# A change to a kernel

A Trainium2 kernel in raw Bass. Each change is traced through the code before it is run; then its result is given, and at the end why.

## The inputs

From the reference program:

~~~python
kernel_name = 'mk_early_fusion_d1_tok_img1024_r4_38bcdd'
~~~

The reference program's inputs, by name, type and shape:

~~~text
x: float32 [64, 3, 84, 84]
txt: float32 [64, 77, 256]
L0_tok_W: float32 [768, 256]
L0_attn_Wq: float32 [256, 256]
L0_attn_Wk: float32 [256, 256]
L0_attn_Wv: float32 [256, 256]
L0_attn_gq: float32 [16]
L0_attn_gk: float32 [16]
L0_attn_Wo: float32 [256, 256]
L0_attn_bo: float32 [256]
L0_attn_ln_w: float32 [256]
L0_attn_ln_b: float32 [256]
L0_ffn_Wg: float32 [256, 8]
L0_ffn_W1: float32 [8, 256, 1024]
L0_ffn_b1: float32 [8, 1024]
L0_ffn_W2: float32 [8, 1024, 256]
L0_ffn_b2: float32 [8, 256]
~~~

## The kernel

This version passes the check below. Parts that the changes do not touch are left out, as marked.

~~~python
from contextlib import ExitStack
import numpy as np
import concourse.bass as bass
from concourse import mybir
F32 = mybir.dt.float32
BF16 = mybir.dt.bfloat16
I32 = mybir.dt.int32
U32 = mybir.dt.uint32
ALU = mybir.AluOpType
ACT = mybir.ActivationFunctionType
AX = mybir.AxisListType
P = 128
B, C_IN, IMG, PATCH = 64, 3, 84, 16
GRID = IMG // PATCH
N_PATCH = GRID * GRID
N_TXT = 77
N = N_PATCH + N_TXT
D = 256
KC = D // P
FLAT = C_IN * PATCH * PATCH
FLATC = FLAT // P
TOKENS = B * N
HEADS, HD = 16, 16
THRESH, SHARP = 0.29514, 15.0
LN_EPS, NORM_EPS = 1e-05, 1e-12
E, F = 8, 1024
FC = F // P
CAP = 2 * 2 * TOKENS // E
PAIR = 2
SLOTS = B // PAIR
GROUP = 4
GB = GROUP * PAIR
BIAS_PARTS = 3
HALF = HEADS // 2
QKV = 2 * D + D + 2 * HEADS
# ... lines 36 to 38 left out
TILE, PARTS = 256, 2
# ... lines 40 to 43 left out
ROWS = 2 * TOKENS
# ... lines 45 to 47 left out
NQK, NV2, NV1, NR2, NCOLS = 0, 2 * PAIR * HEADS, 2 * PAIR * HEADS + PAIR, 2 * PAIR * HEADS + 2 * PAIR, 2 * PAIR * HEADS + 3 * PAIR
class Steps:
    def __init__(self, eng, sem, per_round=0):
        self.eng, self.sem, self.n, self.base, self.per_round = eng, sem, 0, 0, per_round
    def mark(self, ins):
        self.n += 1
        return ins.then_inc(self.sem, 1)
    def settle(self):
        self.eng.wait_ge(self.sem, self.base + self.n)
    def do(self, ins):
        self.mark(ins)
        self.settle()
# ... lines 60 to 64 left out
    at = steps.n if steps else 0
# ... lines 66 to 78 left out
    for (sem, _), value in zip(waits, values):
# ... lines 80 to 89 left out
        yield steps.mark(nc.vector.scalar_tensor_tensor(out=t, in0=t, scalar=-0.5, in1=x, op0=ALU.mult, op1=ALU.mult))
        last = nc.vector.scalar_tensor_tensor(out=y, in0=t, scalar=1.5, in1=y, op0=ALU.add, op1=ALU.mult)
        yield steps.mark(last) if n < NEWTON_ROUNDS - 1 else last.then_inc(done, 1)
def prepare_and_tokenise(nc, m, dram):
    DEPTH, LOADS = 4, -(-B * N_PATCH // P)
    width = lambda c: min(P, B * N_PATCH - P * c)
    with ExitStack() as ctx:
        sb = lambda n, s, d: ctx.enter_context(nc.sbuf_tensor(n, s, d))
        sem = lambda n: ctx.enter_context(nc.semaphore(n))
# ... lines 99 to 112 left out
        bias = sb("bias", [P, E * D // P], F32)
# ... lines 114 to 120 left out
        ps_tok = [ctx.enter_context(nc.psum_tensor(f"ps_tok{i}", [P, 512], F32)) for i in range(2)]
        ps_bias = ctx.enter_context(nc.psum_tensor("ps_bias", [P, 512], F32))
# ... lines 123 to 141 left out
        def load(eng, c):
            cols = width(c)
            eng.dma_start(pat[:, c % DEPTH].rearrange("p f n -> p (f n)")[:, 0:FLATC * cols],
                          dram["patches"][:, FLATC * P * c:FLATC * P * c + FLATC * cols]).then_inc(pat_in[c % DEPTH], 16)
# ... lines 146 to 219 left out
        def _(dve):
# ... lines 221 to 223 left out
            def split_biases():
                dve.wait_ge(w_in, 16 * 10)
                dve.wait_ge(consts_in, 16 * 2)
                for i in range(3):
                    rest = bias if i == 0 else bias_rest
                    ins = nc.vector.tensor_copy(bias_parts[:, i], rest[:])
# ... lines 230 to 295 left out
def plan_tiles(nc, m, st, small, large):
# ... lines 297 to 301 left out
    first, second, count, halves, full, begin, end, v_start, v_left, rest = [room(E) for _ in range(10)]
    whole_i = room(E).bitcast(I32)
    before = room(E * E).rearrange("p (a b) -> p a b", a=E)
# ... lines 305 to 322 left out
        st.do(v.scalar_tensor_tensor(out=v_start, in0=begin, scalar=float(-size), in1=v_start, op0=ALU.mult, op1=ALU.add))
        st.do(v.scalar_tensor_tensor(out=v_left, in0=begin, scalar=float(size), in1=v_left, op0=ALU.mult, op1=ALU.add))
# ... lines 325 to 343 left out
    st.do(v.tensor_tensor(full, end, begin, ALU.subtract))
    st.do(v.tensor_tensor(v_start, m.centre_e, first, ALU.subtract))
    st.do(v.tensor_copy(v_left, count))
    assign(slice(0, FULL), TILE)
    st.do(v.scalar_tensor_tensor(out=halves, in0=full, scalar=-2.0, in1=halves, op0=ALU.mult, op1=ALU.add))
    queue(halves)
    st.do(v.tensor_scalar(rest, full, float(TILE), None, ALU.mult))
    st.do(v.tensor_tensor(v_start, m.centre_e, first, ALU.subtract))
    st.do(v.tensor_tensor(v_start, v_start, rest, ALU.add))
    st.do(v.tensor_tensor(v_left, count, rest, ALU.subtract))
    assign(slice(FULL, TILES), P)
    st.do(v.tensor_tensor(start, start, rows, ALU.add))
    st.do(v.tensor_tensor(left, left, rows, ALU.subtract))
    for h in range(PARTS):
        st.do(v.tensor_tensor(m.valid[:, :, h], left, m.pos_p[:, h:h + 1].to_broadcast([P, TILES]), ALU.is_gt))
# ... lines 359 to 365 stand in the diff
    with ExitStack() as ctx:
# ... lines 367 to 373 stand in the diff
        inv = sb("inv", [P, 2, NCOLS], F32)
        inv_t = sb("inv_t", [P, NCOLS], F32)
# ... lines 376 to 387 stand in the diff
        gate_q = sb("gate_q", [P, PAIR, HEADS, HD], F32)
# ... lines 389 to 395 stand in the diff
        mask1 = sb("mask1", [P, GB, E], F32)
        mask2 = sb("mask2", [P, GB, E], F32)
        ex = sb("ex", [P, GB, E], F32)
        sg = sb("sg", [P, 2, GB, E], F32)
        top = sb("top", [P, GB, 8], F32)
        masks = sb("masks", [P, GB, 2, E], BF16)
# ... lines 402 to 405 left out
        sums = sb("sums", [P, 2 * E], F32)
        sig_bias = sb("sig_bias", [P, 1], F32)
        bT, bQK0, bQK1, bV, bKT, bC = [pb(n) for n in ("bT", "bQK0", "bQK1", "bV", "bKT", "bC")]
        bS = ctx.enter_context(nc.psum_tensor("bS", [P, 2, 512], F32))
        bQK = [bQK0, bQK1]
        xT_ps = bT[:, 0:PAIR * KC * N].rearrange("p (b k n) -> p b k n", b=PAIR, k=KC)
        qkT_ps = bKT[:, 0:2 * KC * N].rearrange("p (c n) -> p c n", c=2 * KC)
        lg_ps = bT[:, 4 * N:4 * N + PAIR * E]
# ... lines 414 to 425 stand in the diff
            return lambda lag, count: 0 <= s - lag < count
        def run(eng, slot):
            for s in range(TOTAL):
                slot(s, s % RING, known(s))
        def tok_of(s):
            v = dram["tok"].rearrange("(g b n) d -> g n b d", b=PAIR, n=N_PATCH)
            return v[bass.ds(s, 1)].rearrange("o n b d -> (o n) b d")
        def txt_of(s):
            v = dram["txt"].rearrange("(g b) n d -> g n b d", b=PAIR)
            return v[bass.ds(s, 1)].rearrange("o n b d -> (o n) b d")
        def rows_of(t, s):
            v = t[0:TOKENS, :].rearrange("(g b n) d -> g n b d", b=PAIR, n=N)
# ... lines 438 to 447 stand in the diff
                    if late(s, 1):
# ... lines 449 to 462 stand in the diff
        @block.tensor
        def _(pe):
            def transposes(src, done):
                for b in range(PAIR):
# ... lines 467 to 476 stand in the diff
                for kc in range(KC):
                    mm = nc.tensor.matmul(out, lhsT[:, b, kc, :], w[:, kc, cols], start=first and kc == 0, stop=kc == KC - 1, skip_group_check=not first)
                return mm
            def ranks():
                mk = masks[0:N].rearrange("n b c e -> n (b c e)")
                add = lambda out, lhs, rhs, first, last: nc.tensor.matmul(out, lhs, rhs, start=first, stop=last, skip_group_check=True)
# ... lines 483 to 485 left out
                for b in range(GB):
                    mm = add(count_ps, m.ones[0:N, :], mk[:, b * W:(b + 1) * W], b == 0, b == GB - 1)
                mm.then_inc(q["pos_done"], GROUP)
            def slot(s, k, ok):
                p, a, o, r = s - PROJ, s - ATT, s - OUT, s - ROUTE
                has_p, has_a, has_o, has_r = ok(PROJ, SLOTS), ok(ATT, SLOTS), ok(OUT, SLOTS), ok(ROUTE, SLOTS)
                def turn(b):
                    n = 2 * a + b
                    pe.wait_ge(q["qn_ready"], n + 1)
                    if b == 0 and k == PLACE_AT and ok(PLACE, SLOTS):
                        pe.wait_ge(q["pos_read"], s - 1 - ROUTE)
                    if late(n, 1):
                        pe.wait_ge(q["qkT_ready"], n)
                    for c in range(2 * KC):
                        mm = nc.tensor.transpose(qkT_ps[:, c, :], qn[0:N, b, c * P:(c + 1) * P], m.ident_f[0:N, 0:N])
                    mm.then_inc(q["qkT_done"], 1)
                def scores(pair, b, half):
                    n = 2 * pair + b
                    pe.wait_ge(q["qkT_ready"], n + 1)
                    if late(n, 1) or half:
                        pe.wait_ge(q["sig_ready"], 2 * n + half)
                    for c in range(KC):
                        for odd in range(2):
                            for u in range(2):
                                first = 2 * HD * (2 * half + u)
                                rows = slice(first, first + HD * (1 + odd))
                                mm = nc.tensor.matmul(bS[0:N, u, (2 * c + odd) * N:(2 * c + odd + 1) * N], qkT[rows, b, KC + c, :],
                                                      (odd_qT if odd else qkT)[rows, b, c, :], start=True, stop=True)
                    mm.then_inc(q["score_done"], 1)
                def collapse(pair, b):
                    n = 2 * pair + b
                    if b == 0:
                        pe.wait_ge(q["gate_q_ready"], pair + 1)
                    if late(n, 1):
                        pe.wait_ge(q["c_ready"], n)
                    for kc in range(KC):
                        mm = nc.tensor.matmul(bC[:, (2 + kc) * N:(3 + kc) * N], gate_q[0:N, b].rearrange("n h d -> n (h d)")[:, kc * P:(kc + 1) * P],
                                              m.ident_f[0:N, 0:N], start=True, stop=True, skip_group_check=True)
                    if b == 0:
                        pe.wait_ge(q["vgate_ready"], pair + 1)
                    pe.wait_ge(q["sig_ready"], 2 * n + 2)
                    for c in range(KC):
                        for odd in range(2):
                            for j in range(4):
                                mm = nc.tensor.matmul(bC[32 * j:32 * j + 32, c * N:(c + 1) * N], v_pad[0:N, b, 4 * c + j, odd:odd + 2, :].rearrange("n x d -> n (x d)"),
                                                      sig[0:N, b, j // 2, j % 2, 2 * c + odd, :], start=odd == 0, stop=odd == 1, skip_group_check=True)
                    mm.then_inc(q["col_done"], 1)
                def project_qk(b):
                    if b == 0:
                        pe.wait_ge(q["x1T_hi"], p + 1)
                        pe.wait_ge(q["x1T_lo"], p + 1)
# ... lines 537 to 586 stand in the diff
                                     skip_group_check=True)
                    pe.wait_ge(q["c_ready"], 2 * o + 2)
                    for b in range(PAIR):
# ... lines 590 to 606 stand in the diff
                    ranks()
            run(pe, slot)
        @block.scalar
        def _(act):
            def slot(s, k, ok):
                p, a, o = s - PROJ, s - ATT, s - OUT
                has_p, has_a, has_o = ok(PROJ, SLOTS), ok(ATT, SLOTS), ok(OUT, SLOTS)
                def keep_turned(b):
                    n = 2 * a + b
                    act.wait_ge(q["qkT_done"], n + 1)
                    if late(n, 2):
                        act.wait_ge(q["score_done"], 2 * n - 2)
                    nc.scalar.copy(qkT[:, b], qkT_ps)
                    nc.scalar.activation(odd_qT[:, b], qkT_ps[:, 0:KC], ACT.Copy, scale=m.odd).then_inc(q["qkT_ready"], 1)
                def keep_v(b):
                    n = 2 * p + b
                    act.wait_ge(q["v_done"], n + 1)
                    if late(p, 1) and b == 0:
                        act.wait_ge(q["vgate_ready"], p)
                    nc.scalar.copy(vg[0:N, b], bV[0:N, 0:D + 2 * HEADS]).then_inc(q["v_copied"], 1)
                def resonance(pair, b, half):
                    n = 2 * pair + b
                    act.wait_ge(q["score_done"], 2 * n + half + 1)
                    if late(n, 2) and half == 0:
                        act.wait_ge(q["col_done"], n - 1)
                    nc.scalar.activation(sig[0:N, b, half].rearrange("n u j t -> n u (j t)"), bS[0:N, :, 0:4 * N], ACT.Sigmoid,
                                         bias=sig_bias[0:N, :], scale=SHARP).then_inc(q["sig_ready"], 1)
                def keep_gates(pair, b):
                    n = 2 * pair + b
                    act.wait_ge(q["col_done"], n + 1)
                    if late(n, 1):
                        act.wait_ge(q["c_ready"], n)
                    nc.scalar.copy(cg[:], bC[:, 2 * N:4 * N].rearrange("p (k n) -> p k n", n=N)).then_inc(q["cg_ready"], 1)
                def squares_of(b):
                    act.wait_ge(q["qk_done"], 2 * p + b + 1)
                    if b == 0:
# ... lines 643 to 654 stand in the diff
                    if late(r, 1):
# ... lines 656 to 682 stand in the diff
                    nc.scalar.activation(sg[0:N, 1], ex[0:N], ACT.Sigmoid, scale=-1.0).then_inc(q["sg_ready"], GROUP)
                if has_a:
                    resonance(a, 1, 0)
            act.wait_ge(q["bias_set"], 1)
            run(act, slot)
        @block.gpsimd
        def _(pool):
            nc.gpsimd.memset(sig_bias[:], -THRESH * SHARP).then_inc(q["bias_set"], 1)
            nc.gpsimd.memset(v_pad[:], 0.0).then_inc(q["pad_zero"], 1)
            pool.wait_ge(q["pad_zero"], 1)
            def scatter(c, k, ok, b):
                if ok(PLACE, SLOTS):
                    first = (k - PLACE) % RING
                    wait_before_dma(pool, (q["pad_zero"], 1), (q["entry_ready"], c + (GROUP - first)))
                    for i in range(2):
                        nc.gpsimd.indirect_dma_start(dram["table"], bass.IndirectOffsetOnAxis(ap=slot_i[0:N, PAIR * first + b, i:i + 1], axis=0),
                                                     entry[0:N, PAIR * first + b, i, :], None).then_inc(q["scattered"], 16)
            def slot(s, k, ok):
                p, a, o, c = s - PROJ, s - ATT, s - OUT, s - PLACE
                if k != PLACE_AT:
                    scatter(c, k, ok, 0)
                if ok(ATT, SLOTS):
                    pool.wait_ge(q["gate_ready"], a + 1)
                    if late(a, 1):
                        pool.wait_ge(q["col_done"], 2 * a)
                    for b in range(PAIR):
                        ins = nc.gpsimd.tensor_tensor(
                            v_pad[0:N, b, :, 0:3:2, :], vg[0:N, b, 0:D].rearrange("n (j u d) -> n j u d", u=2, d=HD),
                            gate[0:N, b, HEADS:].rearrange("n (j u) -> n j u", u=2).unsqueeze(3).to_broadcast([N, HALF, 2, HD]), ALU.mult)
                    ins.then_inc(q["vgate_ready"], 1)
# ... lines 713 to 717 left out
                if ok(0, SLOTS):
                    pool.wait_ge(q["w_hi_ready"], s + 1)
                    nc.gpsimd.tensor_tensor(m.w_ffn_lo[:, bass.ds(s, 1)].rearrange("p o c -> p (o c)"), w_stage[:],
                                            m.w_ffn_hi[:, bass.ds(s, 1)].rearrange("p o c -> p (o c)"), ALU.subtract).then_inc(q["w_lo_ready"], 1)
# ... lines 722 to 724 left out
        def _(dve):
# ... lines 726 to 739 left out
            def route():
# ... lines 741 to 746 left out
                yield v.tensor_tensor(X, L, wide(col(0)), ALU.subtract).then_inc(q["ex_ready"], GROUP)
            def read_ranks(done):
                dve.wait_ge(q["pos_done"], done)
                st.mark(v.tensor_copy(sums[:], count_ps))
                v.tensor_tensor(places[0:N].rearrange("n b c e -> n b (c e)"), rank_ps[0:N, :].rearrange("n (b w) -> n b w", w=W),
                                m.placed[0:N].unsqueeze(1).to_broadcast([N, GB, W]), ALU.add).then_inc(q["pos_read"], GROUP)
            def place(s):
# ... lines 754 to 764 left out
                yield st.mark(v.tensor_tensor(places[0:N], places[0:N], masks[0:N], ALU.mult))
                st.mark(v.tensor_tensor(EX, EX, M2, ALU.mult))
                if late(s, PLACE + GROUP):
                    dve.wait_ge(q["scattered"], 64 * (s - PLACE))
                yield st.mark(v.tensor_reduce(slot_f[0:N], places[0:N], AX.X, ALU.add))
                st.mark(v.tensor_reduce(col(3), EX, AX.X, ALU.add))
                st.mark(v.reciprocal(col(2), col(2)))
                yield st.mark(v.tensor_copy(slot_i[0:N], slot_f[0:N]))
                st.mark(v.tensor_scalar(col(6), col(2), 1e-9, None, ALU.add))
                st.mark(v.tensor_tensor(col(3), col(3), col(2), ALU.mult))
                yield st.mark(v.tensor_copy(entry[0:N, :, :, 0], m.token_id[0:N].unsqueeze(2).to_broadcast([N, GB, 2])))
                yield st.mark(v.tensor_tensor(col(6), col(6), col(3), ALU.add))
                st.mark(v.tensor_scalar(m.token_id[0:N], m.token_id[0:N], float(GB * N), None, ALU.add))
                yield st.mark(v.reciprocal(col(6), col(6)))
                yield v.tensor_tensor(entry[0:N, :, :, 1], top[0:N, :, 2:4], col(6).to_broadcast([N, GB, 2]), ALU.mult).then_inc(q["entry_ready"], GROUP)
# ... lines 780 to 787 stand in the diff
                    v.tensor_tensor(qn[0:N, b].rearrange("n (h d) -> n h d", d=HD), bQK[b][0:N, :].rearrange("n (h d) -> n h d", d=HD),
                                    now[:, NQK + b * 2 * HEADS:NQK + (b + 1) * 2 * HEADS].unsqueeze(2).to_broadcast([N, 2 * HEADS, HD]),
                                    ALU.mult).then_inc(q["qn_ready"], 1)
                def sum_squares(b):
                    dve.wait_ge(q["sq_ready"], 2 * p + b + 1)
                    at = NQK + b * 2 * HEADS
                    st.mark(v.tensor_reduce(squares[0:N, at:at + 2 * HEADS], qk_sq[0:N, b].rearrange("n (h d) -> n h d", d=HD), AX.X, ALU.add))
                def gate_collapse(pair, b):
                    n = 2 * pair + b
                    dve.wait_ge(q["cg_ready"], n + 1)
# ... lines 798 to 841 stand in the diff
                    chains.append(route())
                if k == PLACE_AT and ok(PLACE, SLOTS):
                    chains.append(place(s))
                st.settle()
                in_turn(st, *chains)
                if has_r:
                    if k == CHOOSE_AT and ok(PLACE - 1, SLOTS):
                        dve.wait_ge(q["ex_ready"], s - ROUTE)
# ... lines 850 to 900 stand in the diff
            dve.wait_ge(q["qkT_done"], 2 * SLOTS)
            st.settle()
            plan_tiles(nc, m, st, qn[:].rearrange("p b c -> p (b c)"), qk_sq[:].rearrange("p b c -> p (b c)"))
            st.settle()
def expert_tiles(nc, m, dram):
    UP, DOWN = 1, 2
    TOTAL = TILES + DOWN
    LOOP_FROM, UNROLL = 4, 2
    with ExitStack() as ctx:
        sb = lambda n, s, d: ctx.enter_context(nc.sbuf_tensor(n, s, d))
        sem = lambda n: ctx.enter_context(nc.semaphore(n))
        pb = lambda n: ctx.enter_context(nc.psum_tensor(n, [P, 512], F32))
# ... lines 913 to 920 left out
        xT = sb("xT", [P, 2, 2, KC, TILE], BF16)
# ... lines 922 to 931 left out
        q = {n: sem(n) for n in names}
# ... lines 933 to 935 left out
        late = lambda v, n: not isinstance(v, int) or v >= n
# ... lines 937 to 951 left out
        def _(sp):
            sp.wait_ge(q["b2_zero"], 1)
            sp.dma_start(b2_rows[0:BIAS_PARTS].rearrange("p e d -> p (e d)"), dram["bias_parts"]).then_inc(q["b2_in"], 16)
            def slot(s, k, ok):
                if ok(0, TILES):
# ... lines 957 to 960 left out
                    sp.dma_start(tab[:, k % 2, 0:n], dram["table"][bass.ds(start, P * n), :].rearrange("(h p) c -> p h c", p=P)).then_inc(tab_in[k % 2], 16)
# ... lines 962 to 964 left out
        def _(pool):
# ... lines 966 to 971 left out
            def slot(s, k, ok):
                d = s - DOWN
                if ok(0, TILES):
                    wait_before_dma(pool, (q["b2_in"], 16), (q["ids_ready"], s + 1), *([(q["turned"], s - 1)] if late(s, 2) else []))
# ... lines 976 to 983 left out
        def _(pe):
            pe.wait_ge(q["b2_in"], 16)
            def slot(s, k, ok):
# ... lines 987 to 989 left out
                if ok(UP, TILES):
# ... lines 991 to 994 left out
                    for c in range(KC):
                        for h in range(row_parts(u)):
                            mm = nc.tensor.transpose(x_ps[:, c, h * P:(h + 1) * P], x[:, (k - UP) % 2, h, c * P:(c + 1) * P], m.ident_f)
                    mm.then_inc(q["turned"], 1)
                if ok(DOWN, TILES):
                    at = k % 2
                    if late(d, 2):
                        pe.wait_ge(q["y_ready"], d - 1)
                    for h in range(row_parts(d)):
# ... lines 1004 to 1006 left out
                        for f in range(FC):
                            if h == 0 and f % 2 == 0:
                                pe.wait_ge(q["act_ready"], (FC // 2) * d + f // 2 + 1)
                            for a, w in ((act_hi, m.w_ffn_hi), (act_lo, m.w_ffn_hi), (act_hi, m.w_ffn_lo)):
                                rhs = w[:, bass.ds(2 * e_down + (2 * E + f // 4), 1), (f % 4) * D:(f % 4 + 1) * D].rearrange("p o d -> p (o d)")
                                mm = nc.tensor.matmul(out, a[:, at, f, rows], rhs, start=False, stop=f == FC - 1 and w is m.w_ffn_lo)
                    mm.then_inc(q["down_done"], 1)
                if ok(UP, TILES):
                    at = (k - UP) % 2
                    pe.wait_ge(q["xT_hi"], u + 1)
                    pe.wait_ge(q["xT_lo"], u + 1)
                    for b in range(FC // 2):
                        if late(u, 1):
                            pe.wait_ge(q["gelu_ready"], (FC // 2) * (u - 1) + b + 1)
                        for f in range(2):
                            parts = [(p, w, kc) for kc in range(KC) for p, w in ((0, m.w_ffn_hi), (1, m.w_ffn_hi), (0, m.w_ffn_lo))]
                            for i, (p, w, kc) in enumerate(parts):
                                lhs = w[:, bass.ds(2 * e_up + kc, 1), (2 * b + f) * P:(2 * b + f + 1) * P].rearrange("p o d -> p (o d)")
                                mm = nc.tensor.matmul(bH[b][:, f * TILE:f * TILE + P * row_parts(u)], lhs, xT[:, at, p, kc, 0:P * row_parts(u)],
# ... lines 1026 to 1029 left out
        def _(act):
            def slot(s, k, ok):
                u = s - UP
                if ok(UP, TILES):
                    at = (k - UP) % 2
# ... lines 1035 to 1038 left out
                    cols = slice(0, P * row_parts(u))
# ... lines 1040 to 1121 left out
        sb = lambda n, s, d: ctx.enter_context(nc.sbuf_tensor(n, s, d))
        self.w_ffn_hi = sb("w_ffn_hi", [P, WCHUNKS, WCH], BF16)
        self.w_ffn_lo = sb("w_ffn_lo", [P, WCHUNKS, WCH], BF16)
        self.w_hi = sb("w_hi", [P, KC, QKV], BF16)
        self.w_lo = sb("w_lo", [P, KC, QKV], BF16)
        self.w_out = sb("w_out", [P, KC, D], F32)
        self.w_gate = sb("w_gate", [P, KC, E], F32)
# ... lines 1129 to 1138 left out
        at = {}
# ... lines 1140 to 1146 left out
        self.below, self.tile_no, self.odd = at["below"], at["tile_no"], at["odd"]
def build(nc, dram):
    dram = dict(dram)
    dram["tok"] = nc.dram_tensor("tok_rows", [B * N_PATCH, D], F32, kind="Internal").ap()
    dram["bias_parts"] = nc.dram_tensor("bias_part_rows", [3, E * D], BF16, kind="Internal").ap()
    dram["xln"] = nc.dram_tensor("xln_rows", [TOKENS, D], F32, kind="Internal").ap()
    dram["table"] = nc.dram_tensor("table_rows", [E * ROWS, 2], F32, kind="Internal").ap()
# ... lines 1154 to 1188 left out
    dram = {k[3:]: nc.dram_tensor(k, v.shape, mybir.dt.from_np(v.dtype), kind="ExternalInput").ap() for k, v in arrays.items()}
# ... lines 1190 to 1193 left out
~~~

## The check

Each version is built for the chip and then run in the instruction-level simulator with its race detector on. The run must end, and the outputs must be finite and agree with the reference within bounds. A version can fail by a data race, a semaphore race, a deadlock, NaN or inf, wrong values, a read of memory that it has not written, or a refusal by the build. The simulator fills memory that was never written with NaN and refuses most reads of bytes that still belong to an earlier tile.

## Change 1, to the kernel above

~~~diff
--- before.py
+++ after.py
@@ -359,7 +359,7 @@
     st.do(v.tensor_copy(m.tile_info[:, 0, :], expert))
     st.do(v.tensor_copy(m.tile_info[:, 1, :], start))
 def fusion_attention(nc, m, dram):
-    PROJ, ATT, OUT, NORM, ROUTE, PLACE = 1, 2, 3, 4, 5, 10
+    PROJ, ATT, OUT, ROUTE, PLACE = 2, 3, 4, 5, 10
     TOTAL = SLOTS + PLACE
     RING = GROUP
     CHOOSE_AT, PLACE_AT = (PLACE - 1) % RING, PLACE % RING
@@ -367,7 +367,8 @@
         sb = lambda n, s, d: ctx.enter_context(nc.sbuf_tensor(n, s, d))
         sem = lambda n: ctx.enter_context(nc.semaphore(n))
         pb = lambda n: ctx.enter_context(nc.psum_tensor(n, [P, 512], F32))
-        h = sb("h", [P, RING, PAIR, D], F32)
+        h = sb("h", [P, 2, PAIR, D], F32)
+        h_again = sb("h_again", [P, 2, PAIR, D], F32)
         stats = sb("stats", [P, 2, PAIR, 6], F32)
         mv = sb("mv", [P, 2, PAIR, 2], F32)
         squares = sb("squares", [P, NCOLS], F32)
@@ -376,12 +377,13 @@
         x1 = sb("x1", [P, PAIR, D], F32)
         x2 = sb("x2", [P, PAIR, D], F32)
         qk_sq = sb("qk_sq", [P, PAIR, 2 * D], F32)
-        x1T = sb("x1T", [P, PAIR, 2, KC, N], BF16)
+        x1T = sb("x1T", [P, 2, PAIR, 2, KC, N], BF16)
         qn = sb("qn", [P, PAIR, 2 * D], F32)
         qkT = sb("qkT", [P, PAIR, 2 * KC, N], F32)
         odd_qT = sb("odd_qT", [P, PAIR, KC, N], F32)
         ln_scale = sb("ln_scale", [P, PAIR], F32)
-        ln_undo = sb("ln_undo", [P, 2, PAIR], F32)
+        ln_undo = sb("ln_undo", [P, RING, PAIR], F32)
+        x2_shift = sb("x2_shift", [P, PAIR], F32)
         sig = sb("sig", [P, PAIR, 2, 2, KC * 2, N], F32)
         vg = sb("vg", [P, PAIR, D + 2 * HEADS], F32)
         gate = sb("gate", [P, PAIR, 2 * HEADS], F32)
@@ -389,7 +391,7 @@
         v_pad = sb("v_pad", [P, PAIR, HALF, 3, HD], F32)
         cg = sb("cg", [P, KC, N], F32)
         cT = sb("cT", [P, PAIR, KC, N], F32)
-        h2 = sb("h2", [P, PAIR, D], F32)
+        h2 = sb("h2", [P, 2, PAIR, D], F32)
         x2T = sb("x2T", [P, PAIR, KC, N], F32)
         w_stage = sb("w_stage", [P, WCH], F32)
         logits = sb("logits", [P, GB, E], F32)
@@ -414,12 +416,13 @@
         W = 2 * E
         rank_ps, count_ps = bKT[:, 0:GB * W], bKT[:, GB * W:(GB + 1) * W]
         names = """x1_ready x1T_done x1T_hi x1T_lo qk_done v_done v_copied sq_ready inv_ready
-            qn_ready qkT_done qkT_ready score_done sig_ready gate_ready gate_q_ready vgate_ready
+            qn_ready qkT_done qkT_ready score_done sig_ready gate_ready gate_q_ready x2_shift_ready vgate_ready
             col_done cg_ready c_ready wo_done h2_ready out_stored x2_ready xln_stored x2T_done x2T_ready lg_done
             lg_read masks_ready pos_done pos_read entry_ready scattered w_loaded w_hi_ready w_lo_ready dve_steps2
             pad_zero bias_set ex_ready sg_ready""".split()
         q = {n: sem(n) for n in names}
-        h_loaded = [sem(f"h_loaded{i}") for i in range(RING)]
+        h_loaded = [sem(f"h_loaded{i}") for i in range(2)]
+        h_again_loaded = [sem(f"h_again_loaded{i}") for i in range(2)]
         block = ctx.enter_context(nc.Block())
         late = lambda x, n: x >= n
         def known(s):
@@ -438,10 +441,11 @@
             return v[bass.ds(s, 1)].rearrange("o n b d -> (o n) b d")
         @block.sync
         def _(sp):
-            def load_h(g, k):
-                sp.dma_start(h[0:N_PATCH, k], tok_of(g)).then_inc(h_loaded[k], 16)
-                sp.dma_start(h[N_PATCH:N, k], txt_of(g)).then_inc(h_loaded[k], 16)
-            load_h(0, 0)
+            def load(dst, g, loaded):
+                sp.dma_start(dst[0:N_PATCH, g % 2], tok_of(g)).then_inc(loaded[g % 2], 16)
+                sp.dma_start(dst[N_PATCH:N, g % 2], txt_of(g)).then_inc(loaded[g % 2], 16)
+            load(h, 0, h_loaded)
+            load(h, 1, h_loaded)
             def slot(s, k, ok):
                 o = s - OUT
                 if ok(0, SLOTS):
@@ -449,14 +453,17 @@
                         sp.wait_ge(q["w_hi_ready"], s)
                         sp.wait_ge(q["w_lo_ready"], s)
                     sp.dma_start(w_stage[:], dram["w_ffn"][bass.ds(s, 1)].rearrange("o p c -> p (o c)")).then_inc(q["w_loaded"], 16)
-                if ok(NORM, SLOTS):
-                    sp.wait_ge(q["x2_ready"], s - NORM + 1)
-                    sp.dma_start(rows_of(dram["xln"], s - NORM), x2[0:N]).then_inc(q["xln_stored"], 16)
                 if ok(OUT, SLOTS):
                     sp.wait_ge(q["h2_ready"], o + 1)
-                    sp.dma_start(rows_of(dram["out"], o), h2[0:N]).then_inc(q["out_stored"], 16)
-                if ok(-1, SLOTS):
-                    load_h(s + 1, (k + 1) % RING)
+                    sp.dma_start(rows_of(dram["out"], o), h2[0:N, o % 2]).then_inc(q["out_stored"], 16)
+                if ok(OUT - 2, SLOTS):
+                    load(h_again, o + 2, h_again_loaded)
+                if ok(-2, SLOTS):
+                    sp.wait_ge(q["x1_ready"], s + 1)
+                    load(h, s + 2, h_loaded)
+                if ok(OUT, SLOTS):
+                    sp.wait_ge(q["x2_ready"], o + 1)
+                    sp.dma_start(rows_of(dram["xln"], o), x2[0:N]).then_inc(q["xln_stored"], 16)
             run(sp, slot)
             sp.wait_ge(q["out_stored"], 16 * SLOTS)
             sp.wait_ge(q["xln_stored"], 16 * SLOTS)
@@ -467,10 +474,10 @@
                     for kc in range(KC):
                         mm = nc.tensor.transpose(xT_ps[:, b, kc, :], src[0:N, b, kc * P:(kc + 1) * P], m.ident_f[0:N, 0:N])
                 mm.then_inc(done, 1)
-            def product(out, xT, b, hi, lo, cols, first=True):
+            def product(out, at, b, hi, lo, cols, first=True):
                 parts = [(x, w, kc) for kc in range(KC) for x, w in ((0, hi), (1, hi), (0, lo))]
                 for i, (x, w, kc) in enumerate(parts):
-                    mm = nc.tensor.matmul(out, xT[:, b, x, kc, :], w[:, kc, cols], start=first and i == 0, stop=i == len(parts) - 1,
+                    mm = nc.tensor.matmul(out, x1T[:, at, b, x, kc, :], w[:, kc, cols], start=first and i == 0, stop=i == len(parts) - 1,
                                           skip_group_check=not first)
                 return mm
             def exact(out, lhsT, b, w, cols, first=True):
@@ -537,50 +544,24 @@
                     if late(p, 1):
                         pe.wait_ge(q["qn_ready"], 2 * p + b - 1)
                     nc.tensor.matmul(bQK[b][0:N, :], m.ones[:, 0:N], m.bias_rows[:, 0:GATE_AT], start=True, stop=False, skip_group_check=True)
-                    product(bQK[b][0:N, :], x1T, b, m.w_hi, m.w_lo, slice(0, 2 * D), first=False).then_inc(q["qk_done"], 1)
+                    product(bQK[b][0:N, :], p % 2, b, m.w_hi, m.w_lo, slice(0, 2 * D), first=False).then_inc(q["qk_done"], 1)
                 def project_v(b):
                     n = 2 * p + b
                     if late(n, 1):
                         pe.wait_ge(q["v_copied"], n)
-                    if b == 0 and ok(OUT + 1, SLOTS):
-                        pe.wait_ge(q["h2_ready"], o)
-                    product(bV[0:N, 0:D + 2 * HEADS], x1T, b, m.w_hi, m.w_lo, slice(2 * D, QKV))
+                    if b == 0 and has_o:
+                        pe.wait_ge(q["h2_ready"], o + 1)
+                    product(bV[0:N, 0:D + 2 * HEADS], p % 2, b, m.w_hi, m.w_lo, slice(2 * D, QKV))
                     nc.tensor.matmul(bV[0:N, D:D + 2 * HEADS], m.ones[:, 0:N], m.bias_rows[:, GATE_AT:OUT_AT], start=False, stop=True,
                                      skip_group_check=True).then_inc(q["v_done"], 1)
                 if has_a:
                     turn(0)
                 if has_p:
                     project_qk(0)
-                if has_o:
-                    scores(o, 1, 1)
-                if has_p:
-                    project_qk(1)
-                if has_r:
-                    pe.wait_ge(q["x2_ready"], r + 1)
-                    if has_p:
-                        pe.wait_ge(q["x1T_lo"], p + 1)
-                        pe.wait_ge(q["x1T_hi"], p + 1)
-                    elif ok(ROUTE + 1, SLOTS):
-                        pe.wait_ge(q["lg_read"], r)
-                    transposes(x2, q["x2T_done"])
-                if has_a:
-                    turn(1)
+                if has_a:
                     scores(a, 0, 0)
                 if has_o:
-                    collapse(o, 1)
-                if has_r:
-                    pe.wait_ge(q["x2T_ready"], r + 1)
-                    for b in range(PAIR):
-                        mm = exact(lg_ps[0:N, b * E:(b + 1) * E], x2T, b, m.w_gate, slice(0, E))
-                    mm.then_inc(q["lg_done"], 1)
-                if has_p:
-                    project_v(0)
-                if has_a:
-                    scores(a, 0, 1)
-                if has_p:
-                    project_v(1)
-                if has_o:
-                    pe.wait_ge(q["v_copied"], 2 * p + 2 if has_p else 2 * SLOTS)
+                    pe.wait_ge(q["v_copied"], 2 * min(p, SLOTS))
                     if late(o, 1) and not has_p:
                         pe.wait_ge(q["h2_ready"], o)
                     nc.tensor.matmul(bV[0:N, :], m.ones[:, 0:N], m.bias_rows[:, OUT_AT:BIASES].unsqueeze(1).to_broadcast([P, PAIR, D]), start=True, stop=False,
@@ -590,17 +571,40 @@
                         mm = exact(bV[0:N, b * D:(b + 1) * D], cT, b, m.w_out, slice(0, D), first=False)
                     mm.then_inc(q["wo_done"], 1)
                 if has_a:
+                    scores(a, 0, 1)
+                if has_p:
+                    project_qk(1)
+                if has_a:
+                    turn(1)
+                    collapse(a, 0)
                     scores(a, 1, 0)
+                if has_r:
+                    pe.wait_ge(q["x2_ready"], r + 1)
+                    if late(s, 1):
+                        pe.wait_ge(q["x1T_lo"], min(s, SLOTS))
+                    if late(r, 1):
+                        pe.wait_ge(q["lg_read"], r)
+                    transposes(x2, q["x2T_done"])
+                if has_p:
+                    project_v(0)
+                if has_a:
+                    scores(a, 1, 1)
+                if has_r:
+                    pe.wait_ge(q["x2T_ready"], r + 1)
+                    for b in range(PAIR):
+                        mm = exact(lg_ps[0:N, b * E:(b + 1) * E], x2T, b, m.w_gate, slice(0, E))
+                    mm.then_inc(q["lg_done"], 1)
+                if has_p:
+                    project_v(1)
+                if has_a:
+                    collapse(a, 1)
                 if ok(0, SLOTS):
                     pe.wait_ge(q["x1_ready"], s + 1)
                     if has_r:
                         pe.wait_ge(q["lg_read"], r + 1)
                     elif late(s, 1):
                         pe.wait_ge(q["x1T_lo"], s)
-                        pe.wait_ge(q["x1T_hi"], s)
                     transposes(x1, q["x1T_done"])
-                if has_a:
-                    collapse(a, 0)
                 if k == CHOOSE_AT and ok(PLACE - 1, SLOTS):
                     pe.wait_ge(q["masks_ready"], s - ROUTE)
                     pe.wait_ge(q["qkT_ready"], 2 * a + 2 if has_a else 2 * SLOTS)
@@ -643,12 +647,29 @@
                         if late(p, 1):
                             act.wait_ge(q["inv_ready"], s)
                     nc.scalar.activation(qk_sq[0:N, b], bQK[b][0:N, :], ACT.Square).then_inc(q["sq_ready"], 1)
+                def keep_x2(b):
+                    if b == 0:
+                        act.wait_ge(q["x2_shift_ready"], o + 1)
+                        if late(o, 1):
+                            act.wait_ge(q["xln_stored"], 16 * o)
+                            act.wait_ge(q["x2T_done"], o)
+                    ins = nc.scalar.activation(x2[0:N, b], h2[0:N, o % 2, b], ACT.Identity, bias=x2_shift[0:N, b:b + 1],
+                                               scale=inv[0:N, k % 2, NV2 + b:NV2 + b + 1])
+                    if b == PAIR - 1:
+                        ins.then_inc(q["x2_ready"], 1)
                 if has_a:
                     keep_turned(0)
                 if has_p:
                     squares_of(0)
-                if has_o:
-                    resonance(o, 1, 1)
+                if has_a:
+                    resonance(a, 0, 0)
+                    resonance(a, 0, 1)
+                if has_p:
+                    squares_of(1)
+                if has_a:
+                    keep_turned(1)
+                    keep_gates(a, 0)
+                    resonance(a, 1, 0)
                 if ok(ROUTE, SLOTS):
                     r = s - ROUTE
                     act.wait_ge(q["x2T_done"], r + 1)
@@ -656,27 +677,24 @@
                         act.wait_ge(q["lg_done"], r)
                     nc.scalar.copy(x2T[:], xT_ps).then_inc(q["x2T_ready"], 1)
                 if has_p:
-                    squares_of(1)
-                if has_a:
-                    keep_turned(1)
-                    resonance(a, 0, 0)
-                if has_o:
-                    keep_gates(o, 1)
-                if has_p:
                     keep_v(0)
                 if has_a:
-                    resonance(a, 0, 1)
+                    resonance(a, 1, 1)
                 if has_p:
                     keep_v(1)
                 if ok(0, SLOTS):
                     act.wait_ge(q["w_loaded"], 16 * (s + 1))
                     nc.scalar.copy(m.w_ffn_hi[:, bass.ds(s, 1)].rearrange("p o c -> p (o c)"), w_stage[:]).then_inc(q["w_hi_ready"], 1)
+                if has_o:
+                    keep_x2(0)
+                    keep_x2(1)
+                if has_a:
+                    keep_gates(a, 1)
+                if ok(0, SLOTS):
                     act.wait_ge(q["x1T_done"], s + 1)
-                    if late(s, 1):
-                        act.wait_ge(q["v_done"], 2 * s)
-                    nc.scalar.copy(x1T[:, :, 0], xT_ps).then_inc(q["x1T_hi"], 1)
-                if has_a:
-                    keep_gates(a, 0)
+                    if late(s, 2):
+                        act.wait_ge(q["v_done"], 2 * s - 2)
+                    nc.scalar.copy(x1T[:, s % 2, :, 0], xT_ps).then_inc(q["x1T_hi"], 1)
                 if k == CHOOSE_AT and ok(PLACE - 1, SLOTS):
                     act.wait_ge(q["ex_ready"], s - ROUTE)
                     nc.scalar.activation(sg[0:N, 0], ex[0:N], ACT.Sigmoid)
@@ -780,8 +798,7 @@
             def slot(s, k, ok):
                 p, a, o, r = s - PROJ, s - ATT, s - OUT, s - ROUTE
                 has_p, has_a, has_o, has_r = ok(PROJ, SLOTS), ok(ATT, SLOTS), ok(OUT, SLOTS), ok(ROUTE, SLOTS)
-                t, has_n = s - NORM, ok(NORM, SLOTS)
-                now, was, undo = inv[0:N, k % 2], inv[0:N, (k + 1) % 2], ln_undo[0:N, k % 2]
+                now, was = inv[0:N, k % 2], inv[0:N, (k + 1) % 2]
                 def normalise(b):
                     if late(p, 1):
                         dve.wait_ge(q["qkT_done"], 2 * p + b - 1)
@@ -798,44 +815,59 @@
                     if b == 0 and late(pair, 1):
                         dve.wait_ge(q["wo_done"], pair)
                     v.tensor_tensor(cT[:, b], bC[:, 0:2 * N].rearrange("p (k n) -> p k n", n=N), cg[:], ALU.mult).then_inc(q["c_ready"], 1)
+                if ok(1, SLOTS):
+                    dve.wait_ge(q["x1T_hi"], s)
+                    v.tensor_tensor(x1T[:, (s - 1) % 2, :, 1], xT_ps, x1T[:, (s - 1) % 2, :, 0], ALU.subtract).then_inc(q["x1T_lo"], 1)
+                if has_o:
+                    gate_collapse(o, 1)
                 if has_a:
                     dve.wait_ge(q["v_copied"], 2 * a + 2)
                     st.mark(v.tensor_tensor(gate[0:N], vg[0:N, :, D:], was[:, NQK:NV2].rearrange("n (b h) -> n b h", b=PAIR), ALU.mult))
                 if ok(0, SLOTS):
-                    dve.wait_ge(h_loaded[k], (s - k) * (32 // RING) + 32)
+                    dve.wait_ge(h_loaded[s % 2], 32 * (s // 2 + 1))
                     for b in range(PAIR):
-                        st.mark(v.bn_stats(stats[0:N, 0, b], h[0:N, k, b]))
+                        st.mark(v.bn_stats(stats[0:N, 0, b], h[0:N, s % 2, b]))
+                if has_a:
                     st.settle()
+                    v.tensor_copy(gate_q[0:N], gate[0:N, :, 0:HEADS].unsqueeze(3).to_broadcast([N, PAIR, HEADS, HD])).then_inc(q["gate_q_ready"], 1)
+                    v.tensor_tensor(gate[0:N, :, HEADS:], gate[0:N, :, HEADS:], ln_undo[0:N, a % RING].unsqueeze(2).to_broadcast([N, PAIR, HEADS]),
+                                    ALU.mult).then_inc(q["gate_ready"], 1)
+                if has_o:
+                    dve.wait_ge(q["wo_done"], o + 1)
+                    dve.wait_ge(h_again_loaded[o % 2], 32 * (o // 2 + 1))
+                    if late(o, 2):
+                        dve.wait_ge(q["x2_ready"], o - 1)
+                        dve.wait_ge(q["out_stored"], 16 * (o - 1))
+                    v.tensor_tensor(h2[0:N, o % 2], bV[0:N, :].rearrange("n (b d) -> n b d", b=PAIR), h_again[0:N, o % 2],
+                                    ALU.add).then_inc(q["h2_ready"], 1)
+                    dve.wait_ge(q["h2_ready"], o + 1)
+                    for b in range(PAIR):
+                        st.mark(v.bn_stats(stats[0:N, 1, b], h2[0:N, o % 2, b]))
                 if has_p:
                     sum_squares(0)
+                st.settle()
                 if ok(0, SLOTS):
                     for b in range(PAIR):
                         st.mark(v.bn_aggr(mv[0:N, 0, b], stats[0:N, 0, b]))
+                if has_o:
+                    for b in range(PAIR):
+                        st.mark(v.bn_aggr(mv[0:N, 1, b], stats[0:N, 1, b]))
+                st.settle()
+                if ok(0, SLOTS):
+                    st.mark(v.tensor_scalar(squares[0:N, NV1:NR2], mv[0:N, 0, :, 1], LN_EPS, None, ALU.add))
+                if has_o:
+                    st.mark(v.tensor_scalar(squares[0:N, NV2:NV1], mv[0:N, 1, :, 1], LN_EPS, None, ALU.add))
                 if ok(0, SLOTS):
                     st.settle()
-                    st.mark(v.tensor_scalar(squares[0:N, NV1:NR2], mv[0:N, 0, :, 1], LN_EPS, None, ALU.add))
+                    st.do(v.reciprocal(squares[0:N, NR2:NCOLS], squares[0:N, NV1:NR2]))
+                    st.do(v.tensor_tensor(squares[0:N, NR2:NCOLS], squares[0:N, NR2:NCOLS], mv[0:N, 0, :, 1], ALU.mult))
+                    st.mark(v.tensor_scalar(squares[0:N, NR2:NCOLS], squares[0:N, NR2:NCOLS], LN_EPS, None, ALU.add))
                 if has_p:
                     sum_squares(1)
-                if ok(0, SLOTS):
-                    st.settle()
-                    st.mark(v.reciprocal(squares[0:N, NR2:NCOLS], squares[0:N, NV1:NR2]))
-                if has_a:
-                    st.settle()
-                    v.tensor_tensor(gate[0:N, :, HEADS:], gate[0:N, :, HEADS:], undo.unsqueeze(2).to_broadcast([N, PAIR, HEADS]),
-                                    ALU.mult).then_inc(q["gate_ready"], 1)
-                if ok(0, SLOTS):
-                    st.settle()
-                    st.mark(v.tensor_tensor(squares[0:N, NR2:NCOLS], squares[0:N, NR2:NCOLS], mv[0:N, 0, :, 1], ALU.mult))
-                if has_o:
-                    gate_collapse(o, 1)
-                if has_p:
                     st.settle()
                     st.mark(v.tensor_scalar(squares[0:N, NQK:NV2], squares[0:N, NQK:NV2], NORM_EPS * NORM_EPS, None, ALU.max))
-                if ok(0, SLOTS):
-                    st.settle()
-                    st.mark(v.tensor_scalar(squares[0:N, NR2:NCOLS], squares[0:N, NR2:NCOLS], LN_EPS, None, ALU.add))
                 chains = []
-                if ok(0, SLOTS) or has_p or has_n:
+                if ok(0, SLOTS) or has_p or has_o:
                     chains.append(inverse_sqrt(nc, st, q["inv_ready"], now, squares[0:N], inv_t[0:N]))
                 if k == CHOOSE_AT and ok(PLACE - 1, SLOTS):
                     dve.wait_ge(q["lg_read"], s - ROUTE)
@@ -850,51 +882,29 @@
                     dve.wait_ge(q["lg_done"], r + 1)
                     at = slice(PAIR * ((k - ROUTE) % RING), PAIR * ((k - ROUTE) % RING + 1))
                     v.tensor_copy(logits[0:N, at], lg_ps[0:N, :].rearrange("n (b e) -> n b e", e=E)).then_inc(q["lg_read"], 1)
-                if ok(0, SLOTS) or has_p or has_n:
+                if ok(0, SLOTS) or has_p or has_o:
                     dve.wait_ge(q["inv_ready"], s + 1)
+                if has_o:
+                    if late(o, 1):
+                        dve.wait_ge(q["x2_ready"], o)
+                    v.scalar_tensor_tensor(out=x2_shift[0:N], in0=mv[0:N, 1, :, 0], scalar=-1.0, in1=now[:, NV2:NV1],
+                                           op0=ALU.mult, op1=ALU.mult).then_inc(q["x2_shift_ready"], 1)
                 if ok(0, SLOTS):
+                    st.mark(v.tensor_tensor(ln_undo[0:N, s % RING], now[:, NR2:NCOLS], squares[0:N, NR2:NCOLS], ALU.mult))
                     st.mark(v.tensor_tensor(ln_scale[0:N], now[:, NV1:NR2], now[:, NR2:NCOLS], ALU.mult))
-                    st.do(v.tensor_tensor(undo, now[:, NR2:NCOLS], squares[0:N, NR2:NCOLS], ALU.mult))
+                if has_p:
+                    normalise(0)
+                if has_a:
+                    gate_collapse(a, 0)
+                if has_p:
+                    normalise(1)
+                if ok(0, SLOTS):
+                    st.settle()
                     if late(s, 1):
                         dve.wait_ge(q["x1T_done"], s)
                     for b in range(PAIR):
-                        ins = v.tensor_scalar(x1[0:N, b], h[0:N, k, b], mv[0:N, 0, b, 0:1], ln_scale[0:N, b:b + 1], ALU.subtract, ALU.mult)
+                        ins = v.tensor_scalar(x1[0:N, b], h[0:N, s % 2, b], mv[0:N, 0, b, 0:1], ln_scale[0:N, b:b + 1], ALU.subtract, ALU.mult)
                     ins.then_inc(q["x1_ready"], 1)
-                if has_n:
-                    if late(t, 1):
-                        dve.wait_ge(q["xln_stored"], 16 * t)
-                        dve.wait_ge(q["x2T_done"], t)
-                    for b in range(PAIR):
-                        ins = v.tensor_scalar(x2[0:N, b], h2[0:N, b], mv[0:N, 1, b, 0:1], now[:, NV2 + b:NV2 + b + 1], ALU.subtract, ALU.mult)
-                    ins.then_inc(q["x2_ready"], 1)
-                if has_p:
-                    normalise(0)
-                    normalise(1)
-                if has_a:
-                    dve.wait_ge(q["gate_ready"], a + 1)
-                    v.tensor_copy(gate_q[0:N], gate[0:N, :, 0:HEADS].unsqueeze(3).to_broadcast([N, PAIR, HEADS, HD])).then_inc(q["gate_q_ready"], 1)
-                if has_o:
-                    dve.wait_ge(q["wo_done"], o + 1)
-                    if late(o, 1):
-                        dve.wait_ge(q["x2_ready"], o)
-                        dve.wait_ge(q["out_stored"], 16 * o)
-                    v.tensor_tensor(h2[0:N], bV[0:N, :].rearrange("n (b d) -> n b d", b=PAIR), h[0:N, (k - OUT) % RING],
-                                    ALU.add).then_inc(q["h2_ready"], 1)
-                    dve.wait_ge(q["h2_ready"], o + 1)
-                    for b in range(PAIR):
-                        st.mark(v.bn_stats(stats[0:N, 1, b], h2[0:N, b]))
-                    st.settle()
-                if ok(0, SLOTS):
-                    dve.wait_ge(q["x1T_hi"], s + 1)
-                    v.tensor_tensor(x1T[:, :, 1], xT_ps, x1T[:, :, 0], ALU.subtract).then_inc(q["x1T_lo"], 1)
-                if has_o:
-                    for b in range(PAIR):
-                        st.mark(v.bn_aggr(mv[0:N, 1, b], stats[0:N, 1, b]))
-                if has_a:
-                    gate_collapse(a, 0)
-                if has_o:
-                    st.settle()
-                    st.mark(v.tensor_scalar(squares[0:N, NV2:NV1], mv[0:N, 1, :, 1], LN_EPS, None, ALU.add))
                 if k == CHOOSE_AT and ok(PLACE - 1, SLOTS):
                     read_ranks(s - ROUTE)
             run(dve, slot)
~~~

### Trace

**1. The hunks in order.**
- Stages: PROJ 2, ATT 3, OUT 4, ROUTE 5; NORM goes.
- Buffers: `h` shrinks to two slots. `h_again`, `x1T` and `h2` have two, `ln_undo` has RING, and `x2_shift` is new.
- Semaphores: `x2_shift_ready` is new; `h_loaded` and `h_again_loaded` have two each.
- SP: loads and stores are reordered, and `h` is read again into `h_again`.
- PE: new order over bV, bT, bS, bC, bQK; waits move.
- ACT: new order; `keep_x2` makes x2; `x1T` is indexed by `s % 2`.
- DVE: x1T low half and `gate_collapse(o,1)` come first; h2 is earlier; x2 leaves DVE.

**2. Space.**
Growth is about 3.7 KiB: x1T +1632, h2 +2048, and h plus h_again equals the old h. Printed parts: w_ffn hi and lo 131072, assuming the 32 chunks of 1024 that the indices imply. w_hi/w_lo 6400, w_out 2048, w_gate 64. The bias row, both identities, `tri` and ones come to about 2880 by inferred shapes. The fusion buffers sum to about 65000, `sig` 13056 among them. That is near 207500 against about 212800. Some constants are left out, so the sum stays open and does not decide the case.

**3. Loading h.**
Prologue: groups 0 and 1. Slot s runs `sp.wait_ge(q["x1_ready"], s + 1)` and loads s+2 into slot `s % 2`. DVE waits `32 * (s // 2 + 1)`: 32 for s=0 and 1, 64 for s=2. Can group 2's increments serve group 0's wait? No: x1_ready 1 follows that wait. `h_again` at s=2,3 loads groups 0,1; at s=4 group 2 follows `h2_ready` 1, which follows the wait for 32. Both pairs have one load round in flight per semaphore.

**4. x1T and bT.**
Slot s: PE transposes x1, ACT writes `x1T[:, s % 2, :, 0]` after `v_done` 2s-2. Group s-2's projection is in this slot and ends at 2(s-2)+2 = 2s-2, so the slot is free. The low half comes in slot s+1 after `x1T_hi` s+1. Projection in slot s+2 waits both at p+1. x2's transposes wait `x1T_lo` at min(s, SLOTS) before overwriting bT; x1's then wait `lg_read` r+1. The removed `x1T_hi` wait is covered, since the low half itself waits for it.

**5. bV.**
In slot 10, p=8, o=6. The output bias waits `v_copied` 16, covering groups 0 to 7. `project_v(0)` waits `h2_ready` 7, which that slot's DVE addition gives. With no projection, `if late(o, 1) and not has_p` waits for the preceding h2. No bank access is left loose.

**6. Attention order and cycles.**
PE `scores(a,0,1)` needs sig_ready 4a+1; ACT has resonance(a,0,0) after `keep_turned(0)` and `squares_of(0)`, whose transposes and product precede it on PE. `collapse(a,0)` needs c_ready 2a = 2o+2, from DVE's opening `gate_collapse(o,1)`; that waits on cg_ready from the preceding ACT slot. `scores(a,1,1)` needs 4a+3, from ACT before its x2T copy. `collapse(a,1)` needs c_ready 2a+1: DVE reaches `gate_collapse(a,0)` after `lg_done`, which PE issues earlier. ACT's `keep_x2` needs `x2_shift_ready`, which DVE gives before that. No cycle closes.

**7. gate, gate_q, cT, v_pad.**
Does gate_q in slot s overwrite what collapse(a-1,1) still reads? `gate_collapse(o,1)` waited cg_ready 2o+2, and `keep_gates` waited col_done 2o+2 = 2a. The gate product waits `v_copied` 2a+2, whose `keep_v(0)` waited the previous vgate. cT[:,0] is rewritten after `wo_done` a, cT[:,1] one slot later; Pool waits col_done 2a.

**8. Statistics on DVE.**
bn_stats of h2 follows a wait on `h2_ready`; settles separate stats, aggregation and squares. `ln_undo[s % RING]` is written in slot s, read in s+3 and rewritten in s+4. `was` in slot s holds group s-3's factors, equal to a. The Trainium skill says a DVE read-after-write needs a semaphore, and these reads have one.

**9. x2 on ACT.**
x2_shift is [N, 2], rewritten after `x2_ready` o. `inv` columns were complete before `x2_shift_ready` rose; the same buffer is rewritten two slots later, after the next slot's x2_ready wait. Activation takes a [P,1] bias and scale. x2 itself waits `xln_stored` 16·o and `x2T_done` o. Only one xln store is outstanding, because the next x2 needs the last store.

**10. h2 and out_stored.**
DVE, `if late(o, 2)`, waits `x2_ready` o-1 and `q["out_stored"], 16 * (o - 1)`. The first covers ACT's read of h2 two groups ago; the second is meant to say that store o-2 has finished. What may be in flight then? SP issues store g after only `sp.wait_ge(q["h2_ready"], o + 1)`. It never waits on out_stored before its end.

Take o=2 at s=6. DVE waits out_stored ≥ 16 before rewriting h2 slot 0. Store 0 was issued at s=4. At s=5 DVE formed h2 for o=1 with no out_stored wait, as `late(1, 2)` is false, so h2_ready 2 let SP issue store 1. Both stores add to one semaphore, 32 in all. Does another line complete store 0 before store 1 is issued? SP's waits between them are on x1_ready, x2_ready, w_hi_ready, w_lo_ready and h2_ready. None depends on out_stored ≥ 16; keep_x2 waits xln_stored, another DMA.

In general store o-1 is issued knowing only that stores to o-3 are done. So 16(o-1) can be reached by increments of store o-1 mixed with store o-2's. The Trainium skill's DMA page says two DMAs in flight sharing a semaphore can satisfy such a wait before the earlier has landed, and that one queue does not order completions. The old `16 * o` wait held one store in flight. That wait then does not order store 0's read of h2 slot 0 before DVE's write.

**11. Remaining places.**
The tail has `out_stored` at 16·SLOTS, the total, so it is unambiguous. plan_tiles reuses qn after qkT_done 2·SLOTS. Routing waits keep their counts.

**12. Weighing.**
One fault stands: the `out_stored` wait with two stores outstanding, first met at o=2. Its ambiguity exists on every schedule under happens-before, though stores a slot apart would rarely overlap in time. The forecast is a semaphore race, with doubt over whether same-queue stores count as ordered; the space total is a smaller risk.

Verdict before the run: it fails with a semaphore race (chance of passing: 37 in 100).

### Result

The version failed with a data race.

~~~text
PsumBankConflict: PSUM bank conflict (core 0): PE WRITE(bS) and the earlier PE WRITE(bS) both use PSUM bank 6, partitions 0-31, and nothing orders them: the earlier instruction is PE instruction #402 and engine PE is only synchronized with PE instructions through #388. PSUM collision: two Tensor Engine matmuls from different row tiles (stationary operands at SBUF partitions 0 and 64, tiling mode 32x128) write the same PSUM bank quadrant (partitions 0-101 and 0-101) without ordering. The PE array runs different row tiles of one tiling mode concurrently; on trn2 this is NRT error 1004 (PSUM_COLLISION) at 4 or more fp32 columns per matmul and silently wrong sums at 1-2 columns.
Prior Instruction I-1202 :  PE Matmult out=[dt.float32@bS_set+306:[[1024, 102], [1, 102]]] in=[dt.float32@odd_qT_set+102:[[408, 32], [1, 102]], dt.float32@qkT_set+306:[[816, 32], [1, 102]]] start_tensor_calc=True stop_tensor_calc=True tile_size=(32, 128) tile_position=(0, 0) 
Current Instruction I-1213 :  PE Matmult wait:S[sig_ready]>=5 out=[dt.float32@bS_set:[[1024, 102], [1, 102]]] in=[dt.float32@qkT_set+52224:[[816, 16], [1, 102]], dt.float32@qkT_set+52428:[[816, 16], [1, 102]]] start_tensor_calc=True stop_tensor_calc=True tile_size=(32, 128) tile_position=(64, 0) 
~~~

## Trying a fix

The earlier write, #402, is `scores(1, 0, 0)`: `qkT_set+306`, row tile 0. The later one waits `sig_ready` >= 5, so n=2, `half`=1, row tile 64. Count 5 should come from `resonance(1, 0, 0)`, after `score_done` 5. But change 1 adds `resonance(a, 1, 0)` after `keep_gates(a, 0)` and leaves the old call at the end of ACT's slot. Pair 0 thus gives five increments, the fifth without new scores, and PE stays synchronized only through #388. A repair must give one increment per half. The early call must stay: `scores(a, 1, 1)` needs 4a+3 before `collapse(a, 1)`, which ACT awaits ahead of the old call. The separate shared-semaphore fault of step 10 is mended too: SP waits for `out_stored` before the next store.

~~~diff
--- before.py
+++ after.py
@@ -456,4 +456,6 @@
                 if ok(OUT, SLOTS):
                     sp.wait_ge(q["h2_ready"], o + 1)
+                    if late(o, 1):
+                        sp.wait_ge(q["out_stored"], 16 * o)
                     sp.dma_start(rows_of(dram["out"], o), h2[0:N, o % 2]).then_inc(q["out_stored"], 16)
                 if ok(OUT - 2, SLOTS):
@@ -700,6 +702,4 @@
                     nc.scalar.activation(sg[0:N, 0], ex[0:N], ACT.Sigmoid)
                     nc.scalar.activation(sg[0:N, 1], ex[0:N], ACT.Sigmoid, scale=-1.0).then_inc(q["sg_ready"], GROUP)
-                if has_a:
-                    resonance(a, 1, 0)
             act.wait_ge(q["bias_set"], 1)
             run(act, slot)
~~~

Four increments of `sig_ready` per pair make each `scores` wait cover every earlier write of bS, so row tiles 0 and 64 are ordered. With SP's new wait, store o-1 is issued only after the increments that DVE's wait for 16(o-1) counts, and no engine is needed in return, so no cycle arises. No buffer grows. The remaining risk is a later hazard that the early stop hid, perhaps resting on a left-out line. Chance of passing: 83 in 100.

The patched version passed the check.

The run confirms the count of `sig_ready`: with the tail call gone, the message is absent and the check passes; the patched version was not run on a chip. Removing the call cures the fault and gives up nothing. SP's `out_stored` wait, never tested alone, mends step 10 with more order than needed: it gives up the overlap of two output stores and holds later loads behind it. A semaphore per `h2` slot would keep both.

## Why change 1 failed

A surplus increment can satisfy a wait for a count early unless it is ordered after the wait or after the increments that the wait counted; here it comes before the one that was meant. That follows from the counting; the row-tile rule comes from the message and the Trainium skill's PSUM page. Before the change, `resonance(o, 1, 1)` and three calls for `a` gave four increments per slot, one per half.

A chip could be harmed (not run): PE may overwrite scores that ACT has not read, or collide with ACT's read. Whether the named PE pair would overlap is unclear: that skill's TensorE page lets matmuls of different row groups run at once, but here the output product's matmuls stand between the two in PE's order.

The trace in hindsight. Step 6 failed. It states that `scores(a,0,1)` needs sig_ready 4a+1 and looks for cycles, but does not count producers. Its source for 4a+3 is false from a=1 on: there count 7 is reached by `resonance(1, 0, 1)`, not by the call before the x2T copy. The last ACT lines of the diff are context, and the call that made the surplus, `if has_a:` with `resonance(a, 1, 0)`, stands after them in the kernel, outside every hunk. Reading the hunks alone misses it.

Step 10's second fault, two stores sharing `out_stored`, is mended in the patched version, but no run isolated it. By the code it is a semaphore race (not run): the increments of store o-1 come neither after DVE's wait for 16(o-1) nor after all the increments that this wait counts. Step 12's "One fault stands" is therefore false, and its forecast of a semaphore race is not what the run reported. Step 2's growth is 3704 bytes, about 3.6 KiB.

To carry over. When calls that increment a counting semaphore are reordered, list every call left in the whole slot, unchanged tail included, and compare increments per trip with the waiter's formula.
